# A change to a kernel

A Trainium2 kernel in raw Bass. Each change is traced through the code before it is run; then its result is given, and at the end why.

## The inputs

The reference program's inputs, by name, type and shape:

~~~text
L0_attn_X: float32 [2, 1024, 128]
L0_attn_Wq: float32 [8, 8]
L0_attn_Wk: float32 [8, 8]
L0_attn_Wv: float32 [8, 8]
L0_attn_Wo: float32 [128, 128]
L0_attn_bo: float32 [128]
L0_ffn_w_gate: float32 [128, 8]
L0_ffn_b_gate: float32 [8]
L0_ffn_W1: float32 [8, 128, 512]
L0_ffn_b1: float32 [8, 512]
L0_ffn_W2: float32 [8, 512, 128]
L0_ffn_b2: float32 [8, 128]
L1_attn_W_attn: float32 [128, 384]
L1_attn_b_attn: float32 [384]
L1_attn_W_proj: float32 [128, 128]
L1_attn_b_proj: float32 [128]
L1_attn_bias_table: float32 [32, 16]
L1_ffn_W_gate: float32 [128, 8]
L1_ffn_b_gate: float32 [8]
L1_ffn_W1: float32 [8, 128, 128]
L1_ffn_b1: float32 [8, 128]
L1_ffn_W2: float32 [8, 128, 128]
L1_ffn_b2: float32 [8, 128]
L2_attn_Wq: float32 [128, 128]
L2_attn_bq: float32 [128]
L2_attn_Wk: float32 [128, 128]
L2_attn_bk: float32 [128]
L2_attn_Wv: float32 [128, 128]
L2_attn_bv: float32 [128]
L2_attn_Wo: float32 [128, 128]
L2_attn_bo: float32 [128]
L2_ffn_w_gate: float32 [352, 128]
L2_ffn_w_up: float32 [352, 128]
L2_ffn_w_down: float32 [128, 352]
L3_attn_ln_w: float32 [128]
L3_attn_ln_b: float32 [128]
L3_attn_Wh: float32 [128, 512]
L3_attn_bh: float32 [512]
L3_attn_Wqk: float32 [128, 128]
L3_attn_bqk: float32 [128]
L3_attn_qk_w: float32 [4, 128]
L3_attn_qk_b: float32 [4, 128]
L3_attn_rel_table: float32 [32]
L3_attn_Wout: float32 [256, 128]
L3_attn_bout: float32 [128]
L3_ffn_attn_mask: bool [512, 512]
L3_ffn_Wg: float32 [128, 16]
L3_ffn_Wq: float32 [16, 128, 64]
L3_ffn_bq: float32 [16, 64]
L3_ffn_Wkv: float32 [16, 128, 128]
L3_ffn_bkv: float32 [16, 128]
L3_ffn_Wo: float32 [16, 64, 128]
L3_ffn_bo: float32 [128]
L3_ffn_ln_g: float32 [128]
L3_ffn_ln_b: float32 [128]
~~~

## The kernel

This version passes the check below. Parts that the changes do not touch are left out, as marked.

~~~python
from contextlib import ExitStack
import numpy as np
import concourse.bass as bass
from concourse import mybir
F32 = mybir.dt.float32
BF16 = mybir.dt.bfloat16
I32 = mybir.dt.int32
ALU = mybir.AluOpType
ACT = mybir.ActivationFunctionType
AX = mybir.AxisListType
P = 128
BATCH = 2
SEQ = 1024
TOK = BATCH * SEQ
NT = TOK // P
BT = SEQ // P
HEADS = 16
HD = P // HEADS
# ... lines 19 to 25 left out
VW = 32
QUAD = 4
NQUAD = BATCH * HEADS // QUAD
# ... lines 29 to 44 left out
class Order:
    def __init__(self, nc, ctx, eng, name):
        self.eng, self.sem, self.n, self.base = eng, nc.alloc_semaphore(name), 0, None
    def done(self, ins):
        self.n += 1
        ins.then_inc(self.sem, 1)
    def settle(self):
        if self.base is None:
            self.eng.wait_ge(self.sem, self.n)
        else:
            self.eng.wait_ge(self.sem, self.base + self.n)
# ... lines 56 to 67 left out
def front_phase(nc, S, name, layer, xn, loads=None):
    with nc.cleanup_on_exit(), ExitStack() as ctx:
        sb = lambda n, s, d=F32: ctx.enter_context(nc.sbuf_tensor(f"{name}_{n}", s, d))
        sem = lambda n: nc.alloc_semaphore(f"{name}_{n}")
        W = CT * P
# ... lines 73 to 87 left out
        x_loaded = [sem(f"x_loaded{c}") for c in range(CHUNKS)]
        stored = [sem(f"stored{i}") for i in range(2)]
        (weights_loaded, gate_loaded, ones_set, ones_loaded, eps_set, var_ready, std_ready, xn_ready, turned,
         copied, proj, evac, rest_ready, mid_ready, split, v_proj, v_done, v_filled, gated, shifted, exped, picked,
         totalled, total_kept, ranked, routed) = (sem(n) for n in (
# ... lines 93 to 102 left out
            which = sb("which", [P, NB])
# ... lines 104 to 153 left out
        def _(act):
# ... lines 155 to 170 left out
            for c in range(CHUNKS + 1):
# ... lines 172 to 179 left out
                for side in range(2):
# ... lines 181 to 186 left out
                    to = parts[:, k % 2, side, 0, :]
                    by = scale if side == 0 else 1.0
                    if layer == 0:
                        nc.scalar.activation(full[:, j % 2, :], ps[:, j % 3, :], ACT.Copy, scale=by)
                        nc.scalar.activation(to, ps[:, j % 3, :], ACT.Copy, scale=by).then_inc(evac, 1)
                    else:
                        bias = S.bqk[:, side:side + 1]
                        nc.scalar.activation(full[:, j % 2, :], ps[:, j % 3, :], ACT.Identity, bias=bias, scale=by)
                        nc.scalar.activation(to, ps[:, j % 3, :], ACT.Identity, bias=bias, scale=by).then_inc(evac, 1)
# ... lines 196 to 202 left out
        def _(dve):
# ... lines 204 to 217 left out
            def normalise(c):
                dve.wait_ge(std_ready, c + 1)
                own.step(nc.vector.reciprocal(rstd[:, CT * c:CT * (c + 1)], std[:, CT * c:CT * (c + 1)]))
                for t in range(CT * c, CT * (c + 1)):
                    nc.vector.tensor_scalar(xn[:, t, 0:P], S.x[:, t, :], mv[:, t, 0:1], rstd[:, t:t + 1],
                                            ALU.subtract, ALU.mult).then_inc(xn_ready, 1)
            def divide(j):
                dve.wait_ge(evac, j + 1)
                nc.vector.tensor_tensor(rest[:, j % 2, :], full[:, j % 2, :], parts[:, j // 2 % 2, j % 2, 0, :],
                                        ALU.subtract).then_inc(rest_ready, 1)
# ... lines 228 to 231 left out
            def values(k):
# ... lines 233 to 236 left out
                to = v[:, CT * k // BT, :, t:t + CT, 0:HD]
                src = pv[:, k % 2, :].rearrange("p (t h d) -> p h t d", h=HEADS, d=HD)
                if layer == 0:
                    nc.vector.tensor_copy(to, src).then_inc(v_done, 1)
                else:
                    nc.vector.tensor_tensor(to, src, S.bv[:].rearrange("p (h d) -> p h d", h=HEADS).unsqueeze(2)
                                            .to_broadcast([P, HEADS, CT, HD]), ALU.add).then_inc(v_done, 1)
            def route():
# ... lines 245 to 264 left out
                nc.vector.tensor_tensor(xn[:, :, P], mx[:, 1, :], mx[:, 4, :], ALU.mult).then_inc(routed, 1)
# ... lines 266 to 301 left out
        def _(pool):
            if first:
                nc.gpsimd.memset(ones_row[:], 1.0).then_inc(ones_set, 1)
                nc.gpsimd.memset(S.vo[:, 1:, :], 0.0).then_inc(v_filled, 1)
                pool.wait_ge(v_filled, 1)
            nc.gpsimd.memset(v[:, :, :, :, HD:HD + 1], 1.0).then_inc(v_filled, 1)
        @block.sync
        def _(sp):
            if first:
# ... lines 311 to 314 left out
                for jj in range(2):
                    sp.dma_start(S.b_still[64 * jj + ROWS:64 * jj + SROWS].rearrange("r b p t -> r (b p) t"),
                                 ones_row[:].unsqueeze(1).to_broadcast([2, 4, SEQ])).then_inc(ones_loaded, 16)
            for k in range(CHUNKS):
                to = S.stack[k // 2, :, :, :, k % 2 * W:(k % 2 + 1) * W]
# ... lines 320 to 330 left out
def unit_columns(unit, causal):
    return (512 * unit[2], min(512 * (unit[2] + 1), (unit[1] + 1) * P)) if causal else (0, SEQ)
def first_pass_starts(uses, groups, lows, causal):
# ... lines 334 to 336 left out
    before = np.cumsum([0] + cost * 3) / total
# ... lines 338 to 340 left out
    rows = LATENCY[causal]
    ahead = max(before[uses.index("turn") + 1] + rows, before[n + uses.index("late") + 1] + rows - begun[second])
# ... lines 343 to 362 stand in the diff
             for k in range(1 + h if causal else 1) for jj in range(2)]
    uses = units[:2] + ["late"] + units[2:18] + ["turn"] + units[18:]
    USES = len(uses)
    LATE, TURN = uses.index("late"), uses.index("turn")
    PAIR_END = [uses.index((pr, BT - 1, 1 if causal else 0, 1)) + 1 for pr in range(2)]
    NM, WIDE = (4, 512) if causal else (2, SEQ)
    groups = [(h, kt) for h in range(2) for kt in range(4 * h + 4 if causal else BT)]
    lows = [max(kt * P - 512 * h, 0) if causal else 0 for h, kt in groups]
    starts = first_pass_starts(uses, groups, lows, causal)
# ... lines 372 to 377 stand in the diff
    A_DMA, B_DMA = (96, 176) if causal else (64, 112)
    AROWS, BROWS = (ROWS + BT, SROWS + BT) if causal else (ROWS, SROWS)
    COLS = HALF if causal else P
    assert G % 2 == 0 and starts[0] < USES + LATE
    with nc.cleanup_on_exit(), ExitStack() as ctx:
        sb = lambda n, s, d=F32: ctx.enter_context(nc.sbuf_tensor(f"{name}_{n}", s, d))
        sem = lambda n: nc.alloc_semaphore(f"{name}_{n}")
        slot_v = sb("slot_v", [P, 2, QUAD, BT, VW])
# ... lines 386 to 388 left out
        probs = sb("probs", [P, 2, QUAD, 512])
        negmax = sb("negmax", [P, 2, 2 * BT])
        negmax2 = sb("negmax2", [P, 2 * BT])
        if weights is not None:
# ... lines 393 to 402 stand in the diff
        acc = ctx.enter_context(nc.psum_tensor(f"{name}_acc", [P, 512], F32))
        a_loaded = [sem(f"a_loaded{pr}") for pr in range(2)]
        b_loaded = [sem(f"b_loaded{buf}") for buf in range(2)]
        rows_loaded = [sem(f"rows_loaded{pr}") for pr in range(2)]
        zeroed, late_loaded, m_full, m_empty, combined, part_ready, e_full, p_full, p_empty, acc_empty = (
            sem(n) for n in ("zeroed", "late_loaded", "m_full", "m_empty", "combined", "part_ready",
                             "e_full", "p_full", "p_empty", "acc_empty"))
        if sort:
            W = P + NEAR
# ... lines 412 to 419 left out
            masks_loaded, masks_ready, masks_stored = (sem(n) for n in ("masks_loaded", "masks_ready", "masks_stored"))
            table_loaded, rel_filled, bias_parts, bias_stored, scaled = (
                sem(n) for n in ("table_loaded", "rel_filled", "bias_parts", "bias_stored", "scaled"))
            rows_cleared, expert_loaded, rows_sorted, sorted_loaded = (
                sem(n) for n in ("rows_cleared", "expert_loaded", "rows_sorted", "sorted_loaded"))
# ... lines 425 to 428 left out
        def _(sp):
# ... lines 430 to 438 left out
            def load_b(q, buf):
# ... lines 440 to 445 left out
                sp.dma_start(slot_v[:, buf].rearrange("p j t c -> p (j t c)"),
                             S.vo[:, bass.ds(q + 1, 1), :].rearrange("p o c -> p (o c)")).then_inc(b_loaded[buf], 16)
                if causal:
                    for j in range(QUAD):
                        sp.dma_start(bias_b[64 * (j % 2):64 * (j % 2 + 1), buf, j // 2],
                                     S.hankel(q * QUAD + j, None)).then_inc(b_loaded[buf], 16)
# ... lines 452 to 457 left out
            def load_masks():
# ... lines 459 to 461 left out
                for jj in range(2):
                    a, b = (slice(64 * jj + n, 64 * jj + n + BT) for n in (ROWS, SROWS))
                    sp.dma_start(S.a_moving[a], keys(2)).then_inc(masks_stored, 16)
                    sp.dma_start(S.a_still[a], mask16[:, 1:2, :].to_broadcast([BT, 2, SEQ])).then_inc(masks_stored, 16)
# ... lines 466 to 477 left out
            for q in range(NQUAD):
                if q:
                    sp.wait_ge(m_empty, NM + q * USES + (LATE + 1))
# ... lines 481 to 484 left out
                sp.wait_ge(m_empty, NM + q * USES + (TURN + 1))
# ... lines 486 to 494 left out
            sp.wait_ge(m_empty, NM + NQUAD * USES + 1)
            load_rows(NQUAD - 1, 1)
            if sort:
                load_masks()
                sp.wait_ge(bias_parts, 6)
                for copy in range(BATCH):
                    sp.dma_start(S.trow.ap()[copy * HEADS:(copy + 1) * HEADS], bparts).then_inc(bias_stored, 16)
                sp.wait_ge(bias_stored, 16 * BATCH)
                sp.wait_ge(masks_stored, 14 * 16)
        @block.gpsimd
        def _(pool):
# ... lines 506 to 513 left out
            def add_bias():
                if loads:
                    pool.wait_ge(late_loaded, 16 * len(loads))
                nc.gpsimd.tensor_tensor(S.x[:], S.x[:], S.b_row[:, layer, :].unsqueeze(1).to_broadcast([P, NT, P]),
                                        ALU.add).then_inc(biased, 1)
                pool.wait_ge(biased, 1)
            def sort_rows(tiles):
                pool.wait_ge(rows_cleared, 16)
                for t in tiles:
                    nc.gpsimd.indirect_dma_start(
                        out=S.sorted_dram, out_offset=bass.IndirectOffsetOnAxis(ap=S.slot[:, t:t + 1], axis=0),
                        in_=S.xr[:, t, :], in_offset=None).then_inc(rows_sorted, 16)
            def load_experts(experts):
                for e in experts:
# ... lines 528 to 550 stand in the diff
                load_late(slice(0, third))
# ... lines 552 to 588 stand in the diff
                pe.wait_ge(m_empty, max(NM + units_done, n + 1))
                if quads_done and causal:
# ... lines 591 to 593 left out
            def a_use(q, use):
                bank = (q * USES + use) % NM
                if uses[use] in ("late", "turn"):
                    late = uses[use] == "late"
                    transpose_maxima(q * USES + use, q * USES + (use - 2), q if late else 0, 1 if late else 0)
# ... lines 599 to 603 left out
                pe.wait_ge(m_empty, q * USES + (use + 1))
# ... lines 605 to 651 left out
            def values(q, g, buf):
# ... lines 653 to 655 left out
                pe.wait_ge(p_full, q * STEPS + (g * QUAD + QUAD + NE))
# ... lines 657 to 692 left out
            def first_pass(n, end):
                for n in range(n, end):
                    if n < NQUAD * USES:
                        yield from a_use(n // USES, n % USES)
                    elif n == NQUAD * USES:
                        transpose_maxima(n, n, NQUAD, 1)
                    elif n == NQUAD * USES + 1 and sort:
                        bias_rows()
                    elif n >= tiles_from and (n - tiles_from) % tile_every == 0 and (n - tiles_from) // tile_every < BT:
                        projected((n - tiles_from) // tile_every)
                        yield
            def projected(t):
                n = tiles_from + t
# ... lines 706 to 712 stand in the diff
                pe.wait_ge(rel_filled, 1)
                pe.wait_ge(m_empty, NQUAD * USES + 2)
                for side in range(2):
                    last = nc.tensor.matmul(mbank[0:HEADS, 1, 512 * side:512 * side + W], rel,
# ... lines 717 to 721 left out
            for q in range(NQUAD):
# ... lines 723 to 725 left out
        def _(act):
# ... lines 727 to 733 left out
            def copy_out(n):
# ... lines 735 to 737 left out
                nc.scalar.copy(S.vo[:, q, 512 * h:512 * (h + 1)], acc[:]).then_inc(acc_empty, 1)
# ... lines 739 to 750 left out
        def _(dve):
            dve.sem_inc(m_empty, NM)
            nc.vector.memset(negmax[:], 0.0).then_inc(zeroed, 1)
            if sort:
                nc.vector.memset(rel[BUCKETS:BUCKETS + 1, :], 1.0).then_inc(rel_filled, 1)
            dve.wait_ge(zeroed, 1)
            def split(index, number, loads, bank, h):
# ... lines 758 to 760 left out
                src = mbank[0:2 * BT, bank, 0:P]
                nc.vector.tensor_copy(mparts[:, h, 0, :], src).then_inc(part_ready, 1)
# ... lines 763 to 777 stand in the diff
                    elif what == "turn":
                        split(index, q * 2 + 2, q * 64 if loaded else None, (index - 1) % NM, 0)
                    else:
# ... lines 781 to 783 left out
                        to = negmax2 if k else negmax[:, qt // HTILES, :]
                        left, right = unit_columns(what, causal)
                        nc.vector.tensor_reduce(to[:, at:at + 1], mbank[:, (index - 1) % NM, 0:right - left],
# ... lines 787 to 794 left out
            if sort:
                dve.wait_ge(m_full, NQUAD * USES + 2)
                nc.vector.tensor_copy(brow, mbank[0:HEADS, 1, 0:W]).then_inc(bias_parts, 1)
# ... lines 798 to 806 left out
                nc.vector.tensor_copy(bparts[:, 3, :], mbank[0:HEADS, 1, 512:512 + W]).then_inc(bias_parts, 1)
# ... lines 808 to 812 left out
                for at, by in ((0, 1.0), (2, 1.0 / GROUP), (4, 1.0), (6, 1.0 / GROUP)):
                    nc.vector.tensor_scalar(S.aff3[:, at:at + 2], S.aff3_raw[:, at:at + 2], by, None, ALU.mult
# ... lines 815 to 818 left out
            if weights is not None:
                own = Order(nc, ctx, dve, f"{name}_dve")
                for i in range(2):
                    part = weights[:, i * blocks * FP4:(i + 1) * blocks * FP4]
# ... lines 823 to 830 stand in the diff
            dve.wait_ge(m_empty, NM + NQUAD * USES + 1 + BT)
def expert_of(nc, S, b, engine):
    return nc.values_load(S.expert_at[0:1, b:b + 1], engines=(engine,), min_val=0, max_val=EXPERTS - 1,
                          skip_runtime_bounds_check_because="the routing clamps it to the experts there are")
def experts_and_projection(nc, S, name):
    BETWEEN = [9, 12, 15, 18]
    YB = 6
    with nc.cleanup_on_exit(), ExitStack() as ctx:
        sb = lambda n, s, d=F32: ctx.enter_context(nc.sbuf_tensor(f"{name}_{n}", s, d))
        sem = lambda n: nc.alloc_semaphore(f"{name}_{n}")
        xT = sb("xT", [P, 2, P])
        hid = sb("hid", [P, 2, MLP, P])
        raw = sb("raw", [P, 2, P])
# ... lines 844 to 859 stand in the diff
        block = ctx.enter_context(nc.Block())
        piece = lambda e, at, n: S.expert[:, bass.ds(e, 1), at:at + n].rearrange("p o c -> p (o c)")
# ... lines 862 to 864 left out
        def _(pe):
# ... lines 866 to 870 left out
            def hidden(b):
                pe.wait_ge(x_ready, b + 1)
                pe.wait_ge(w_ready, b + 1)
# ... lines 874 to 888 left out
            def project(i):
                if i >= 2:
                    pe.wait_ge(added, i - 1)
                if i == 0:
                    pe.wait_ge(divided, 1)
                project_tile(nc, S, 0, BT + i, pr[:, i % 2, 0:P]).then_inc(product, 1)
# ... lines 895 to 923 left out
        def _(dve):
            nc.vector.tensor_copy(token[:], S.sorted[:, :, P + 1]).then_inc(tokens_ready, 1)
            at = {}
            def take_weights(b):
# ... lines 928 to 930 left out
                nc.vector.tensor_copy(own[:, b % 3, :], piece(at[b], 0, OUT_W)).then_inc(w_ready, 1)
# ... lines 932 to 936 left out
            def project(i):
                dve.wait_ge(product, i + 1)
                nc.vector.tensor_tensor(S.x[:, BT + i, :], pr[:, i % 2, 0:P], S.x[:, BT + i, :], ALU.add
                                        ).then_inc(added, 1)
            def result(b):
# ... lines 942 to 948 left out
                nc.vector.tensor_scalar(y[:, b % YB, :], raw[:, b % 2, :], S.sorted[:, b, P:P + 1], None,
                                        ALU.mult).then_inc(y_ready, 1)
            take_weights(0)
# ... lines 952 to 958 stand in the diff
                    take(b + 2)
                if b in BETWEEN:
                    project(BETWEEN.index(b))
# ... lines 962 to 968 stand in the diff
            for i in range(4):
                dve.wait_ge(returned[i], 16)
                part = slice(i * NT // 4, (i + 1) * NT // 4)
                nc.vector.tensor_tensor(S.x[:, part, :], S.x[:, part, :], back[:, part, :], ALU.add).then_inc(summed, 1)
            dve.wait_ge(summed, 4)
        @block.gpsimd
        def _(pool):
            pool.wait_ge(tokens_ready, 1)
            for b in range(NB):
                pool.wait_ge(y_ready, b + 1)
                nc.gpsimd.indirect_dma_start(
# ... lines 980 to 994 stand in the diff
                sp.wait_ge(sent[i], 16 * ((NB - 1 - i) // YB + 1))
            for i in range(4):
# ... lines 997 to 1002 left out
def moe_phase(nc, S, name, w_gate, gate_bias, w1, b1, w2, b2):
# ... lines 1004 to 1010 left out
    with nc.cleanup_on_exit(), ExitStack() as ctx:
        sb = lambda n, s, d=F32: ctx.enter_context(nc.sbuf_tensor(f"{name}_{n}", s, d))
        sem = lambda n: nc.alloc_semaphore(f"{name}_{n}")
        logit, tie, pick, left, pick2, w = (
            sb(n, [P, NT, E]) for n in ("logit", "tie", "pick", "left", "pick2", "w"))
        mx = sb("mx", [P, 4, NT])
# ... lines 1017 to 1031 stand in the diff
             "gated", "w_ready", "w_turned", "wT_ready", "w_stored", "wE_loaded", "h_full", "h_done", "y_full",
             "b_full", "b_empty", "added"))
        block = ctx.enter_context(nc.Block())
        @block.tensor
        def _(pe):
# ... lines 1037 to 1046 left out
            def output(i):
                c, e = pairs[i]
                pe.wait_ge(h_done, i + 1)
                if i >= 2:
                    pe.wait_ge(added, CT * (i - 1))
# ... lines 1052 to 1064 left out
            def project(k):
                if k:
                    pe.wait_ge(projected, k)
                else:
                    pe.wait_ge(divided, 1)
                for t in range(CT):
                    last = project_tile(nc, S, 1, BT + CT * k + t, pr[:, t * P:(t + 1) * P])
                last.then_inc(product, 1)
            hidden(0)
            for i in range(len(pairs)):
# ... lines 1075 to 1079 left out
                if i == 0:
                    pe.wait_ge(w_ready, 1)
# ... lines 1082 to 1086 left out
        def _(act):
            for i, (c, e) in enumerate(pairs):
                if i >= 2:
                    act.wait_ge(y_full, i - 1)
                act.wait_ge(h_full, i + 1)
                nc.scalar.activation(hid[:, i % 2, :], hp[:, i % HB, :], ACT.Relu, bias=b1[:, e:e + 1]
# ... lines 1093 to 1108 stand in the diff
            sp.dma_start(S.w_dram.rearrange("e (t p) -> t e p", p=P), wT[:]).then_inc(w_stored, 16)
            sp.wait_ge(w_stored, 16)
# ... lines 1111 to 1113 left out
        def _(dve):
            own = Order(nc, ctx, dve, f"{name}_dve")
            spread = lambda a: a.unsqueeze(2).to_broadcast([P, NT, E])
            def best(i, src, out):
                own.step(nc.vector.tensor_reduce(mx[:, i, :], src[:], AX.X, ALU.max))
                own.step(nc.vector.tensor_tensor(tie[:], src[:], spread(mx[:, i, :]), ALU.is_ge))
                own.step(nc.vector.tensor_tensor(tie[:], tie[:], S.falling[:].unsqueeze(1).to_broadcast([P, NT, E]),
# ... lines 1121 to 1129 stand in the diff
            best(0, logit, pick)
            own.step(nc.vector.scalar_tensor_tensor(left[:], pick[:], -3e38, logit[:], ALU.mult, ALU.add))
            best(2, left, pick2)
            own.step(nc.vector.tensor_tensor(pick[:], pick[:], pick2[:], ALU.add))
            nc.vector.tensor_tensor(w[:], logit[:], pick[:], ALU.mult).then_inc(w_ready, 1)
            dve.wait_ge(w_ready, 1)
# ... lines 1136 to 1138 left out
            for i, (c, e) in enumerate(pairs):
                dve.wait_ge(y_full, i + 1)
                if (c, e) == (2, 0):
                    dve.wait_ge(projected, len(PROJECT))
                for t in range(CT):
                    if done >= CT:
                        dve.wait_ge(added, done - CT + 1)
# ... lines 1146 to 1149 left out
                    last.then_inc(added, 1)
                if i in PROJECT:
                    k = PROJECT.index(i)
                    part = S.x[:, BT + CT * k:BT + CT * (k + 1), :]
                    dve.wait_ge(product, k + 1)
                    nc.vector.tensor_tensor(part, part, pr[:].rearrange("p (t c) -> p t c", c=P), ALU.add
                                            ).then_inc(projected, 1)
                if e == E - 1:
                    dve.wait_ge(b_full, c + 1)
                    part = S.x[:, CT * c:CT * (c + 1), :]
                    dve.wait_ge(added, done)
# ... lines 1161 to 1186 left out
def second_phase(nc, S, name):
# ... lines 1188 to 1191 left out
    W = CT * P
    HALF = NT * P // 2
    with nc.cleanup_on_exit(), ExitStack() as ctx:
        sb = lambda n, s, d=F32: ctx.enter_context(nc.sbuf_tensor(f"{name}_{n}", s, d))
        sem = lambda n: nc.alloc_semaphore(f"{name}_{n}")
# ... lines 1197 to 1231 left out
        (eps_set, ones_set, var_ready, std_ready, xn_ready, tp_full, tp_empty, q_full, q_expo, q_relu, q_ready, k_full,
         z_ready, k_expo, k_relu, k_ready, v_full, v_ready, kv_full, kv_taken, state_ready, biased, xu_ready, xq_ready,
         o_full, den_ready, r_ready, y_ready, y_turned, y_copied, product, moved,
         gu, siluted, h_ready, rounded, hq_ready, h_turned, h_copied, down, added) = (
            sem(n) for n in (
# ... lines 1237 to 1247 left out
        def _(pe):
# ... lines 1249 to 1320 left out
            def project_y(g):
# ... lines 1322 to 1327 left out
                last.then_inc(product, 1)
# ... lines 1329 to 1343 left out
            def project_down(t):
                pe.wait_ge(h_copied, t + 1)
                if t >= 2:
                    pe.wait_ge(added, t - 1)
# ... lines 1348 to 1382 left out
            pe.wait_ge(kv_taken, BATCH)
# ... lines 1384 to 1392 left out
        def _(act):
# ... lines 1394 to 1421 left out
            def take_y(g):
                act.wait_ge(y_turned, g + 1)
                if g >= 2:
                    act.wait_ge(product, g - 1)
# ... lines 1426 to 1469 left out
        def _(pool):
            spread = lambda a: a.unsqueeze(2).to_broadcast([P, a.shape[1], FP4])
            for c in range(CHUNKS):
                s = slice(CT * c, CT * (c + 1))
                nc.gpsimd.tensor_tensor(xb[:, s], S.x[:, s], S.b_row[:, 5, :].unsqueeze(1).to_broadcast([P, CT, P]),
                                        ALU.add).then_inc(biased, 1)
            for i in range(2):
                pool.wait_ge(xu_ready, i + 1)
                nc.gpsimd.tensor_tensor(fp4_wide(xq[:, i * HALF:(i + 1) * HALF]), fp4_wide(tmp["u"][:]),
                                        spread(tmp["big"][:]), ALU.mult).then_inc(xq_ready, 1)
            for g in range(NG):
# ... lines 1481 to 1483 left out
                nc.gpsimd.tensor_tensor(fp4_wide(hq[:, g % 2, :]), fp4_wide(turns[g % 2]["u"][:]),
                                        spread(turns[g % 2]["big"][:]), ALU.mult).then_inc(hq_ready, 1)
        @block.vector
        def _(dve):
# ... lines 1488 to 1498 left out
            for c in range(CHUNKS):
                dve.wait_ge(std_ready, c + 1)
                own.step(V.reciprocal(rstd[:, CT * c:CT * (c + 1)], std[:, CT * c:CT * (c + 1)]))
                for t in range(CT * c, CT * (c + 1)):
                    V.tensor_scalar(S.xn[:, t, :], S.x[:, t, :], mv[:, t, 0:1], rstd[:, t:t + 1],
                                    ALU.subtract, ALU.mult).then_inc(xn_ready, 1)
# ... lines 1505 to 1519 left out
            def keys(b):
# ... lines 1521 to 1528 left out
                V.tensor_tensor(state[:, b, 0:P], raw[:], S.same_head[:], ALU.mult).then_inc(state_ready, 1)
# ... lines 1530 to 1541 left out
            def divide(i):
                own.step(V.tensor_tensor(fp4_wide(u), fp4_wide(src(i)), spread(inv), ALU.mult))
                own.step(V.tensor_scalar(magic.bitcast(I32), u.bitcast(I32), 0x7F800000, None, ALU.bitwise_and))
                own.step(V.tensor_scalar(magic, magic, 1.0, 1.5 * 2.0 ** 22, ALU.max, ALU.mult))
# ... lines 1546 to 1548 left out
            def average(g):
                dve.wait_ge(o_full, g + 1)
                o = lq[:, g % 2, 0:G * (P + HEADS)].rearrange("p (t c) -> p t c", t=G)
                V.tensor_scalar(den[:, g % 2], o[:, :, P:P + HEADS], 1e-6, None, ALU.max).then_inc(den_ready, 1)
# ... lines 1553 to 1617 left out
def third_phase(nc, S, name, out):
    with nc.cleanup_on_exit(), ExitStack() as ctx:
        sb = lambda n, s, d=F32: ctx.enter_context(nc.sbuf_tensor(f"{name}_{n}", s, d))
        sem = lambda n: nc.alloc_semaphore(f"{name}_{n}")
        W = CT * P
# ... lines 1623 to 1665 left out
        def _(sp):
# ... lines 1667 to 1669 left out
            sp.dma_start(b_rev[:], bass.AP(S.row3_dram.tensor, 0, [[1, P], [1, P]])).then_inc(rev_loaded, 16)
            to = out.rearrange("b (t p) c -> p (b t) c", p=P)
            for t in range(0, NT, 2):
                sp.wait_ge(added, t + 2)
                sp.dma_start(to[:, t:t + 2, :], S.x[:, t:t + 2, :]).then_inc(written, 16)
            sp.wait_ge(written, 16 * NT // 2)
        @block.tensor
        def _(pe):
# ... lines 1678 to 1739 left out
            def project_out(t):
                pe.wait_ge(gated_ready, t + 1)
                if t >= 2:
                    pe.wait_ge(added, t - 1)
# ... lines 1744 to 1829 left out
        def _(pool):
# ... lines 1831 to 1833 left out
            for c in range(CHUNKS):
                s = slice(CT * c, CT * (c + 1))
                spread = lambda a: a.unsqueeze(1).to_broadcast([P, CT, P])
                nc.gpsimd.tensor_tensor(zg[:, s], z[:, s], spread(S.row3[:, 0, :]), ALU.mult).then_inc(side, 1)
# ... lines 1838 to 1843 left out
        def _(dve):
# ... lines 1845 to 1858 left out
            for c in range(CHUNKS):
# ... lines 1860 to 1865 left out
                for t in range(CT * c, CT * (c + 1)):
                    nc.vector.tensor_scalar(z[:, t, :], S.x[:, t, :], mv[:, t, 0:1], rstd[:, 1, t:t + 1],
                                            ALU.subtract, ALU.mult).then_inc(z_ready, 1)
# ... lines 1869 to 1885 left out
            for c in range(CHUNKS):
                add_bias(2 * c)
                dve.wait_ge(pq_empty, 3 * c + 1)
                for dst, i in ((quad_q, 0), (quad_k, 2), (lin_q, 1)):
                    nc.vector.tensor_scalar(dst[:, chunk(c)], qk[:, c % 2, :], S.aff3[:, i:i + 1],
                                            S.aff3[:, 4 + i:5 + i], ALU.mult, ALU.add).then_inc(quad_ready, 1)
# ... lines 1892 to 1906 left out
            def add(t):
# ... lines 1908 to 1910 left out
                nc.vector.tensor_tensor(S.x[:, t, :], pp[:, t % 2, 0:P], S.x[:, t, :], ALU.add).then_inc(added, 1)
            weights(0)
            for t in range(NT + 1):
                if t + 1 < NT:
                    weights(t + 1)
                if t < NT:
# ... lines 1917 to 1919 left out
                    nc.vector.tensor_tensor(gated[:, t % 2], po[:, t % 2, 0:HIDDEN].rearrange("p (j c) -> p j c", c=P),
                                            gate[:, :, tile(t)], ALU.mult).then_inc(gated_ready, 1)
# ... lines 1922 to 1933 left out
    return np.concatenate([table, turned], axis=1)
# ... lines 1935 to 2025 left out
def network(nc, I, out, layers=(0, 1, 2, 3)):
    with ExitStack() as ctx:
        sb = lambda n, s, d=F32: ctx.enter_context(nc.sbuf_tensor(n, s, d))
        S = Store()
        S.x = sb("x", [P, NT, P])
        S.xn = sb("xn", [P, NT, P])
        S.xnT = sb("xnT", [P, TOK])
        S.ident = sb("ident", [P, P])
        S.anti32 = sb("anti32", [P, P])
        S.anti = sb("anti", [P, P], BF16)
        S.b_row = sb("b_row", [P, 6, P])
        S.b2col = sb("b2col", [P, 1])
        S.same_head = sb("same_head", [P, P])
        S.head_of = sb("head_of", [P, HEADS])
        S.wfp = sb("wfp", [P, 6 * P + 352])
        S.bqk_raw = sb("bqk_raw", [P, 2])
        S.bqk = sb("bqk", [P, 2])
        S.wt0 = sb("wt0", [P, 3, P])
        S.wot = sb("wot", [P, 4, P])
        S.gate_w = sb("gate_w", [P, 2, EXPERTS])
        S.gate_b = sb("gate_b", [P, 2, EXPERTS])
        S.falling = sb("falling", [P, EXPERTS])
        S.b1 = sb("b1", [P, EXPERTS])
        S.ranks = sb("ranks", [P, 3 * P + 2 * EXPERTS + NT + NB])
        S.slot = sb("slot", [P, NT], I32)
        S.expert_at = sb("expert_at", [P, NB], I32)
        S.b2_1 = sb("b2_1", [EXPERTS, P])
        S.w_dram = nc.dram_tensor("w_rows", (EXPERTS, TOK), F32).ap()
        S.quad_mask = sb("quad_mask", [P, 2, P])
        S.lin_mask = sb("lin_mask", [P, P])
        S.table3 = sb("table3", [BUCKETS, 2 * P])
        S.rel3 = sb("rel3", [BUCKETS, 1])
        S.wh3 = sb("wh3", [P, 4 * P])
        S.wqk3 = sb("wqk3", [P, P])
        S.wo3 = sb("wo3", [P, 2, P])
        S.bh3 = sb("bh3", [P, HIDDEN])
        S.col3 = sb("col3", [P, 3])
        S.ln3 = sb("ln3", [P, 2])
        S.row3 = sb("row3", [P, 3, P])
        S.aff3_raw = sb("aff3_raw", [P, 8])
        S.aff3 = sb("aff3", [P, 8])
        S.row3_dram = nc.dram_tensor("row3_dram", (1, 2 * P), F32).ap()
        S.bv = S.b_row[:, 2, :]
        stack = nc.dram_tensor("stack", (BATCH, P, NP_, 2, SEQ), BF16)
        S.trow = nc.dram_tensor("trow", (BATCH * HEADS, PARTS + 1, P + NEAR), BF16)
        S.stack = stack.ap()
        S.stack_heads = S.stack.rearrange("b (h d) n s t -> (b h) (d n) (s t)", h=HEADS)
        def hankel(n, part):
            at = S.trow.ap()[bass.ds(n, 1)].offset
            W = P + NEAR
            if part is None:
                return bass.AP(S.trow, at + P - HALF, [[1, HALF], [W, PARTS], [1, NEARBY]])
            return bass.AP(S.trow, at + part * W + NEAR - NEARBY, [[1, HALF], [1, NEARBY]])
        S.hankel = hankel
        first_half = ctx.enter_context(ExitStack())
        early = lambda n, s, d=F32: first_half.enter_context(nc.sbuf_tensor(n, s, d))
        S.vo = early("vo", [P, NQUAD + 1, SEQ])
        S.a_still = early("a_still", [P, 2, SEQ], BF16)
        S.a_moving = early("a_moving", [P, 2, SEQ], BF16)
# ... lines 2085 to 2092 stand in the diff
        S.empty_rows = I["empty_rows"][:, 0:ROW]
        S.w1_1 = early("w1_1", [P, EXPERTS, P])
        S.w2_1 = early("w2_1", [P, EXPERTS, 1, P])
        layer0 = ctx.enter_context(ExitStack())
        mine = lambda n, s, d=F32: layer0.enter_context(nc.sbuf_tensor(n, s, d))
        S.xr = mine("xr", [P, NT, ROW])
        S.expert = mine("expert", [P, EXPERTS, ERW])
        S.sorted = mine("sorted", [P, NB, ROW])
        S.wqk = [[S.wt0[:, 0, :], S.wt0[:, 1, :]], [S.wa1[:, 0:P], S.wa1[:, P:2 * P]]]
        S.wv = [S.wt0[:, 2, :], S.wa1[:, 2 * P:3 * P]]
        S.buckets, S.bias_table, S.tile_masks = I["buckets"], I["L1_attn_bias_table"], I["tile_masks"]
# ... lines 2104 to 2119 left out
def kernel(**inputs):
# ... lines 2121 to 2124 left out
    given = dict(inputs)
# ... lines 2126 to 2130 left out
    given["buckets3"] = buckets3()
    given["quad_mask"], given["lin_mask"] = group_masks()
    given["head_of"] = np.ascontiguousarray(np.repeat(np.eye(HEADS, dtype=np.float32), HD, axis=0))
    given["ranks"], given["empty_rows"] = rank_tables()
    w1, b1, w2, b2 = (given.pop(f"L0_ffn_{n}") for n in ("W1", "b1", "W2", "b2"))
    given["expert_rows"] = expert_rows(w1, b1, w2, b2)
    turned = lambda n: np.asarray(given.pop(n)).T
    qkv0 = np.zeros((HEADS, HD, 3, HEADS, HD), np.float32)
    for i, n in enumerate("qkv"):
        w = turned(f"L0_attn_W{n}")
# ... lines 2141 to 2150 stand in the diff
    given["same_head"] = np.ascontiguousarray(np.kron(np.eye(HEADS), np.ones((HD, HD))).astype(np.float32))
    for name, value in given.items():
        a = np.ascontiguousarray(value)
        arrays[f"in_{name}"] = a
        args[name] = nc.dram_tensor(f"in_{name}", a.shape, mybir.dt.from_np(a.dtype), kind="ExternalInput").ap()
    out = nc.dram_tensor("out_x", (BATCH, SEQ, P), F32, kind="ExternalOutput").ap()
# ... lines 2157 to 2159 left out
~~~

## The check

Each version is built for the chip and then run in the instruction-level simulator with its race detector on. The run must end, and the outputs must be finite and agree with the reference within bounds. A version can fail by a data race, a semaphore race, a deadlock, NaN or inf, wrong values, a read of memory that it has not written, or a refusal by the build. The simulator fills memory that was never written with NaN and refuses most reads of bytes that still belong to an earlier tile.

## Change 1, to the kernel above

~~~diff
--- before.py
+++ after.py
@@ -343,20 +343,24 @@
     starts = [int(np.searchsorted(before, b + ahead - 1e-9)) for b in begun[:-1]]
     return starts + [starts[0] + n]
 def project_tile(nc, S, layer, t, out):
-    BQ = HEADS // QUAD
-    for q in range(BQ):
-        last = nc.tensor.matmul(out, S.vo[:, t // BT * BQ + q, t % BT * P:(t % BT + 1) * P],
-                                S.heads_out[:, layer, q, :], start=q == 0, stop=q == BQ - 1)
-    return last
-def gather_sums(eng, S, q, sums):
-    return eng.dma_start(sums[:], S.vo[HD:P:VW, q, :].rearrange("j (k c) -> j k c", c=VW))
+    return nc.tensor.matmul(out, S.vo[:, t // BT * (HEADS // QUAD), t % BT * P:(t % BT + 1) * P], S.heads_out[:, layer, :],
+                            start=True, stop=True)
+def gather_sums(eng, S, q):
+    i = q % (HEADS // QUAD)
+    return eng.dma_start(S.sums[VW * i:VW * (i + 1), :], S.vo[HD:P:VW, q, :].rearrange("j (k c) -> j k c", c=P))
+def gather_rows(eng, S, q):
+    i = q % (HEADS // QUAD)
+    return [eng.dma_start(S.vo[VW * j + HD * i:VW * j + HD * (i + 1), q - i, :], S.vo[VW * j:VW * j + HD, q, :])
+            for j in range(QUAD)]
 def store_inverses(eng, S, inverse):
-    return eng.dma_start(S.inverse_dram.rearrange("(p c) -> p c", c=VW), inverse[:])
+    return eng.dma_start(S.inverse_dram.rearrange("(p c) -> p c", c=P), inverse[:])
 def load_inverses(eng, S, inverses):
-    return [eng.dma_start(inverses[VW * j:VW * j + HD, :],
-                          bass.AP(S.inverse_dram.tensor, SEQ * j, [[0, HD], [1, SEQ]])) for j in range(QUAD)]
-def divide_heads(nc, S, q, inverses):
-    return nc.gpsimd.tensor_tensor(S.vo[:, q, :], S.vo[:, q, :], inverses[:], ALU.mult)
+    return [eng.dma_start(inverses[VW * j:VW * (j + 1), :],
+                          bass.AP(S.inverse_dram.tensor, SEQ * j, [[QUAD * SEQ, HEADS // QUAD], [0, HD], [1, SEQ]]))
+            for j in range(QUAD)]
+def divide_heads(nc, S, batch, inverses):
+    to = S.vo[:, batch * (HEADS // QUAD), :]
+    return nc.gpsimd.tensor_tensor(to, to, inverses[:], ALU.mult)
 def attention_phase(nc, S, name, causal, loads=(), weights=None, sort=False):
     HTILES = BT // 2
     units = [(pr, qt, k, jj) for h in range(2) for pr in range(2) for qt in range(HTILES * h, HTILES * (h + 1))
@@ -372,6 +376,7 @@
     G = len(groups)
     STEPS = QUAD * G
     NE = 3
+    BQ = HEADS // QUAD
     layer = 1 if causal else 0
     tiles_from = NQUAD * USES + (2 if sort else 1)
     tile_every = (starts[0] - (tiles_from - NQUAD * USES)) // BT
@@ -393,10 +398,10 @@
             blocks = weights.shape[1] // FP4 // 2
             fp4_tmp = {n: sb(n, [P, blocks * FP4]) for n in ("u", "magic")}
             fp4_tmp.update({n: sb(n, [P, blocks]) for n in ("inv", "big")})
-        sums, inverse = (sb(n, [P, VW]) for n in ("sums", "inverse"))
+        inverse = sb("inverse", [P, P])
         inverses = sb("inverses", [P, SEQ])
-        filled, sums_loaded, inverted, inverse_stored, inverses_loaded, divided, biased = (
-            sem(n) for n in ("filled", "sums_loaded", "inverted", "inverse_stored", "inverses_loaded", "divided", "biased"))
+        sums_loaded, rows_moved, inverted, inverse_stored, inverses_loaded, divided, biased = (
+            sem(n) for n in ("sums_loaded", "rows_moved", "inverted", "inverse_stored", "inverses_loaded", "divided", "biased"))
         mparts = sb("mparts", [2 * BT, 2, 2, P], BF16)
         mbank = ctx.enter_context(nc.psum_tensor(f"{name}_mbank", [P, NM, WIDE], F32))
         ebank = ctx.enter_context(nc.psum_tensor(f"{name}_ebank", [P, NE, 512], F32))
@@ -528,23 +533,29 @@
                     pool.dma_start(S.expert[:, e, :], S.expert_rows[e * P:(e + 1) * P]).then_inc(expert_loaded, 16)
             def gather(q):
                 pool.wait_ge(acc_empty, 2 * q + 3)
-                gather_sums(pool, S, q, sums).then_inc(sums_loaded, 16)
-            def divide(q):
-                pool.wait_ge(inverted, q + 1)
+                if q == BQ:
+                    pool.wait_ge(inverted, 1)
+                gather_sums(pool, S, q).then_inc(sums_loaded, 16)
+                if q % BQ:
+                    pool.wait_ge(sums_loaded, 16 * (q + 1))
+                    for dma in gather_rows(pool, S, q):
+                        dma.then_inc(rows_moved, 16)
+            def divide():
+                pool.wait_ge(inverted, 1)
                 store_inverses(pool, S, inverse).then_inc(inverse_stored, 16)
-                pool.wait_ge(inverse_stored, 16 * (q + 1))
+                pool.wait_ge(inverse_stored, 16)
                 for dma in load_inverses(pool, S, inverses):
                     dma.then_inc(inverses_loaded, 16)
-                pool.wait_ge(inverses_loaded, 64 * (q + 1))
-                divide_heads(nc, S, q, inverses).then_inc(divided, 1)
-                pool.wait_ge(divided, q + 1)
-            nc.gpsimd.memset(inverses[:], 1.0).then_inc(filled, 1)
-            pool.wait_ge(filled, 1)
+                pool.wait_ge(inverses_loaded, 16 * QUAD)
+                pool.wait_ge(rows_moved, 16 * QUAD * (BQ - 1))
+                divide_heads(nc, S, 0, inverses).then_inc(divided, 1)
+                pool.wait_ge(divided, 1)
             if not sort:
                 add_bias()
                 for q in range(NQUAD - 1):
                     gather(q)
-                    divide(q)
+                    if q == BQ:
+                        divide()
             else:
                 third = len(loads) // 3
                 pool.wait_ge(m_full, USES + 5)
@@ -552,37 +563,33 @@
                 pool.wait_ge(m_full, 2 * USES + 5)
                 load_late(slice(third, 2 * third))
                 gather(0)
-                divide(0)
                 pool.wait_ge(m_full, 3 * USES + 10)
                 load_late(slice(2 * third, None))
                 convert_masks()
                 add_bias()
                 gather(1)
-                divide(1)
                 pool.wait_ge(m_full, 4 * USES + 10)
                 pool.dma_start(S.sorted_dram, S.empty_rows).then_inc(rows_cleared, 16)
                 sort_rows(range(NT // 2))
                 gather(2)
-                divide(2)
                 pool.wait_ge(m_full, 5 * USES + 10)
                 load_experts(range(2))
                 sort_rows(range(NT // 2, NT))
                 gather(3)
-                divide(3)
                 pool.wait_ge(m_full, 6 * USES + 10)
                 load_experts(range(2, 5))
                 pool.wait_ge(rows_sorted, 16 * NT)
                 pool.dma_start(S.sorted[:], S.sorted_dram.rearrange("(b p) c -> p b c", p=P)).then_inc(sorted_loaded, 16)
                 gather(4)
-                divide(4)
+                divide()
                 pool.wait_ge(m_full, 7 * USES + 10)
                 load_experts(range(5, EXPERTS))
                 gather(5)
-                divide(5)
                 gather(6)
-                divide(6)
                 pool.wait_ge(sorted_loaded, 16)
                 pool.wait_ge(expert_loaded, 16 * EXPERTS)
+            pool.wait_ge(sums_loaded, 16 * (NQUAD - 1))
+            pool.wait_ge(rows_moved, 16 * QUAD * (NQUAD - 3))
         @block.tensor
         def _(pe):
             def transpose_maxima(n, units_done, quads_done, h):
@@ -706,7 +713,7 @@
                 pe.wait_ge(m_empty, NQUAD * USES + max(t + 2, NM + 1))
                 if sort and t == 0:
                     pe.wait_ge(bias_parts, 6)
-                pe.wait_ge(divided, BATCH * 2)
+                pe.wait_ge(divided, 1)
                 project_tile(nc, S, layer, t, mbank[:, n % NM, 0:P]).then_inc(m_full, 1)
             def bias_rows():
                 pe.wait_ge(table_loaded, 32)
@@ -763,15 +770,13 @@
                 dve.wait_ge(part_ready, number)
                 nc.vector.tensor_tensor(mparts[:, h, 1, :], src, mparts[:, h, 0, :],
                                         ALU.subtract).then_inc(m_empty, 1)
-            def invert(q):
-                dve.wait_ge(sums_loaded, 16 * (q + 1))
-                nc.vector.reciprocal(inverse[:], sums[:]).then_inc(inverted, 1)
+            def invert():
+                dve.wait_ge(sums_loaded, 16 * BQ)
+                nc.vector.reciprocal(inverse[:], S.sums[:]).then_inc(inverted, 1)
             def quad(q, loaded, earlier):
                 for use, what in enumerate(uses):
-                    if use == LATE + 2 and sort and q >= 3:
-                        invert(q - 3)
-                    if use == TURN + 3 and (q + 1 == NQUAD if sort else q >= 2):
-                        invert(q - 2)
+                    if use == TURN + 3 and q == BQ + 2:
+                        invert()
                     index = q * USES + (use + 1)
                     if what == "late":
                         split(index, q * 2 + 1, q * 64 - 64 if earlier else None, (index - 1) % NM, 1)
@@ -823,8 +828,6 @@
                     own.step(fp4_steps(nc, own, part, part, blocks, fp4_tmp))
             dve.wait_ge(biased, 1)
             for t in range(BT):
-                if t == 3:
-                    invert(NQUAD - 2)
                 n = tiles_from + t
                 dve.wait_ge(m_full, n + 1)
                 nc.vector.tensor_tensor(S.x[:, t, :], mbank[:, n % NM, 0:P], S.x[:, t, :], ALU.add).then_inc(m_empty, 1)
@@ -844,16 +847,16 @@
         y = sb("y", [P, YB, P])
         own = sb("own", [P, 3, OUT_W])
         token = sb("token", [P, NB], I32)
-        sums, inverse = (sb(n, [P, VW]) for n in ("sums", "inverse"))
+        inverse = sb("inverse", [P, P])
         inverses = sb("inverses", [P, SEQ])
         back = S.vo[:, 0:TOK // SEQ, :].rearrange("p q s -> p (q s)").rearrange("p (t c) -> p t c", c=P)
         bank = lambda n, k: ctx.enter_context(nc.psum_tensor(f"{name}_{n}", [P, k, 512], F32))
         tp, hp, yp = bank("tp", 1), bank("hp", 2), bank("yp", 1)
         pr = bank("pr", 2)
         (turned, x_ready, h_full, h_done, y_full, raw_ready, y_ready, tokens_ready, summed, w_ready,
-         filled, sums_loaded, inverted, inverse_stored, inverses_loaded, divided, product, added) = (
+         sums_loaded, rows_moved, inverted, inverse_stored, inverses_loaded, divided, product, added) = (
             sem(n) for n in ("turned", "x_ready", "h_full", "h_done", "y_full", "raw_ready", "y_ready",
-                             "tokens_ready", "summed", "w_ready", "filled", "sums_loaded", "inverted", "inverse_stored",
+                             "tokens_ready", "summed", "w_ready", "sums_loaded", "rows_moved", "inverted", "inverse_stored",
                              "inverses_loaded", "divided", "product", "added"))
         sent = [sem(f"sent{i}") for i in range(YB)]
         returned = [sem(f"returned{i}") for i in range(4)]
@@ -952,7 +955,6 @@
             take(0)
             take_weights(1)
             take(1)
-            nc.vector.memset(inverses[:], 1.0).then_inc(filled, 1)
             for b in range(NB):
                 if b + 2 < NB:
                     take_weights(b + 2)
@@ -962,7 +964,7 @@
                 result(b)
                 if b == 0:
                     dve.wait_ge(sums_loaded, 16)
-                    nc.vector.reciprocal(inverse[:], sums[:]).then_inc(inverted, 1)
+                    nc.vector.reciprocal(inverse[:], S.sums[:]).then_inc(inverted, 1)
             for i in range(CT, BT):
                 project(i)
             dve.wait_ge(added, BT)
@@ -980,15 +982,17 @@
                     out=S.spread_dram, out_offset=bass.IndirectOffsetOnAxis(ap=token[:, b:b + 1], axis=0),
                     in_=y[:, b % YB, :], in_offset=None).then_inc(sent[b % YB], 16)
                 if b == 5:
-                    pool.wait_ge(inverses_loaded, 64)
-                    divide_heads(nc, S, NQUAD - 1, inverses).then_inc(divided, 1)
+                    pool.wait_ge(inverses_loaded, 16 * QUAD)
+                    pool.wait_ge(rows_moved, 16 * QUAD)
+                    divide_heads(nc, S, 1, inverses).then_inc(divided, 1)
         @block.sync
         def _(sp):
-            gather_sums(sp, S, NQUAD - 1, sums).then_inc(sums_loaded, 16)
+            gather_sums(sp, S, NQUAD - 1).then_inc(sums_loaded, 16)
+            for dma in gather_rows(sp, S, NQUAD - 1):
+                dma.then_inc(rows_moved, 16)
             sp.wait_ge(inverted, 1)
             store_inverses(sp, S, inverse).then_inc(inverse_stored, 16)
             sp.wait_ge(inverse_stored, 16)
-            sp.wait_ge(filled, 1)
             for dma in load_inverses(sp, S, inverses):
                 dma.then_inc(inverses_loaded, 16)
             for i in range(YB):
@@ -1017,15 +1021,15 @@
         wT = sb("wT", [P, P])
         wE = sb("wE", [E, TOK])
         hid = sb("hid", [P, 2, CH])
-        sums, inverse = (sb(n, [P, VW]) for n in ("sums", "inverse"))
+        inverse = sb("inverse", [P, P])
         inverses = sb("inverses", [P, SEQ])
         gp = ctx.enter_context(nc.psum_tensor(f"{name}_gp", [P, 512], F32))
         bp = ctx.enter_context(nc.psum_tensor(f"{name}_bp", [P, 512], F32))
         hp = ctx.enter_context(nc.psum_tensor(f"{name}_hp", [P, HB, 512], F32))
         yp = ctx.enter_context(nc.psum_tensor(f"{name}_yp", [P, 2, 512], F32))
         pr = ctx.enter_context(nc.psum_tensor(f"{name}_pr", [P, 512], F32))
-        filled, sums_loaded, inverted, inverse_stored, inverses_loaded, divided, product, projected = (
-            sem(n) for n in ("filled", "sums_loaded", "inverted", "inverse_stored", "inverses_loaded", "divided", "product",
+        sums_loaded, rows_moved, inverted, inverse_stored, inverses_loaded, divided, product, projected = (
+            sem(n) for n in ("sums_loaded", "rows_moved", "inverted", "inverse_stored", "inverses_loaded", "divided", "product",
                              "projected"))
         (gated, w_ready, w_turned, wT_ready, w_stored, wE_loaded, h_full, h_done, y_full, b_full, b_empty,
          added) = (sem(n) for n in (
@@ -1093,16 +1097,18 @@
                                      ).then_inc(h_done, 1)
         @block.gpsimd
         def _(pool):
-            pool.wait_ge(inverses_loaded, 64)
-            divide_heads(nc, S, NQUAD - 1, inverses).then_inc(divided, 1)
+            pool.wait_ge(inverses_loaded, 16 * QUAD)
+            pool.wait_ge(rows_moved, 16 * QUAD)
+            divide_heads(nc, S, 1, inverses).then_inc(divided, 1)
             pool.wait_ge(divided, 1)
         @block.sync
         def _(sp):
-            gather_sums(sp, S, NQUAD - 1, sums).then_inc(sums_loaded, 16)
+            gather_sums(sp, S, NQUAD - 1).then_inc(sums_loaded, 16)
+            for dma in gather_rows(sp, S, NQUAD - 1):
+                dma.then_inc(rows_moved, 16)
             sp.wait_ge(inverted, 1)
             store_inverses(sp, S, inverse).then_inc(inverse_stored, 16)
             sp.wait_ge(inverse_stored, 16)
-            sp.wait_ge(filled, 1)
             for dma in load_inverses(sp, S, inverses):
                 dma.then_inc(inverses_loaded, 16)
             sp.wait_ge(wT_ready, 1)
@@ -1121,9 +1127,8 @@
                                                  ALU.mult))
                 own.step(nc.vector.tensor_reduce(mx[:, i + 1, :], tie[:], AX.X, ALU.max))
                 own.step(nc.vector.tensor_tensor(out[:], tie[:], spread(mx[:, i + 1, :]), ALU.is_equal))
-            nc.vector.memset(inverses[:], 1.0).then_inc(filled, 1)
             dve.wait_ge(sums_loaded, 16)
-            nc.vector.reciprocal(inverse[:], sums[:]).then_inc(inverted, 1)
+            nc.vector.reciprocal(inverse[:], S.sums[:]).then_inc(inverted, 1)
             dve.wait_ge(gated, 1)
             own.step(nc.vector.tensor_tensor(logit[:], gp[:, 0:NT * E].rearrange("p (t e) -> p t e", e=E),
                                              gate_bias.unsqueeze(1).to_broadcast([P, NT, E]), ALU.add))
@@ -2085,8 +2090,9 @@
         S.b_still = early("b_still", [P, 2, 2, SEQ], BF16)
         S.b_moving = early("b_moving", [P, 2, 2, 2, 512], BF16)
         S.wa1 = early("wa1", [P, 3 * P])
-        S.inverse_dram = nc.dram_tensor("inverses", (QUAD * SEQ,), F32).ap()
-        S.heads_out = early("heads_out", [P, 2, HEADS // QUAD, P])
+        S.inverse_dram = nc.dram_tensor("inverses", (HEADS * SEQ,), F32).ap()
+        S.sums = early("sums", [P, P])
+        S.heads_out = early("heads_out", [P, 2, P])
         S.sorted_dram = nc.dram_tensor("sorted_rows", (NB * P, ROW), F32).ap()
         S.spread_dram = nc.dram_tensor("spread_rows", (TOK + NB * P, P), F32).ap()
         S.expert_rows = I["expert_rows"]
@@ -2141,10 +2147,10 @@
         for h in range(HEADS):
             qkv0[h, :, i, h, :] = w
     given["qkv0"] = qkv0.reshape(P, 3, P)
-    heads_out = np.zeros((QUAD, VW, 2, HEADS // QUAD, P), np.float32)
+    heads_out = np.zeros((QUAD, HEADS // QUAD, HD, 2, P), np.float32)
     for i, w in enumerate((turned("L0_attn_Wo"), np.asarray(given.pop("L1_attn_W_proj")))):
-        heads_out[:, 0:HD, i] = w.reshape(HEADS // QUAD, QUAD, HD, P).transpose(1, 2, 0, 3)
-    given["heads_out"] = heads_out.reshape(P, 2, HEADS // QUAD, P)
+        heads_out[:, :, :, i] = w.reshape(HEADS // QUAD, QUAD, HD, P).transpose(1, 0, 2, 3)
+    given["heads_out"] = heads_out.reshape(P, 2, P)
     given["turned_weights"] = np.stack([turned(f"L2_attn_W{n}") for n in "qkvo"], axis=1)
     given["L1_ffn_b1"] = turned("L1_ffn_b1")
     given["L3_attn_qk"] = np.concatenate([turned("L3_attn_qk_w"), turned("L3_attn_qk_b")], axis=1)
~~~

### Trace

1. Hunks in order.
 - Helpers: `project_tile` becomes one matmul from slot 0 or 4 of `S.vo`. `gather_sums` writes 32 rows of `S.sums`. New `gather_rows` packs 8-row blocks into the batch's first slot. Store, load and divide of inverses are resized per batch.
 - Attention: `BQ = 4`; `inverse` is [P, P]; `sums` and `filled` go; `rows_moved` arrives; `gather`, `divide` and `invert` are rewritten; the pool's schedule gets one `divide()`, two end waits; `projected` waits `divided, 1`.
 - Experts and MoE: same renames, `rows_moved`, no memset of `inverses`, divide of batch 1.
 - Network: `inverse_dram` has 16*1024 elements, `S.sums` is [P, P], `S.heads_out` is [P, 2, P]; the host array is rearranged.

2. Layout of the packed rows. Quad i of a batch holds heads 4i+j, member j on partitions 32j..32j+7, sum on 32j+8. `gather_rows` sends slot q rows 32j..32j+7 to rows 32j+8i..32j+8i+7 of slot q-i. For q=1 these are rows 8..15 of slot 0; q=3 gives rows 24..31; q=7 gives rows 24..31 of slot 4. With rows 0..7 in place, all 32 rows per member are filled. The host array is (j, i, d, layer, out) after `transpose(1, 0, 2, 3)`, so partition 32j+8i+d carries the weights of head 4i+j, element d. The contraction matches.

3. Layout of the sums. The source is 4 partitions × 8 × 128, the destination 32 × 128, so row 32i+8j+k, column c is head 4i+j at position 128k+c. `store_inverses` puts it at (32i+8j+k)*128+c = (4i+j)*1024+128k+c. `load_inverses` starts at 1024j and steps 4096 over i, 0 over d, 1 over position, landing on row 32j+8i+d. The last index is 1024*3+4096*3+1023 = 16383, inside 16384. All 128 rows of `inverses` are written, so the removed fill of 1.0 has no reader left, nor has `sp.wait_ge(filled, 1)`. Differing dimension counts on the two sides were already used: the old `gather_sums` paired [128, 32] with [4, 32, 32].

4. Row 8 of slot 0 is the sum of quad 0, and quad 1's packing overwrites it. Can the overwrite come before the sum has been read? DMAs on one queue are not ordered, the Trainium skill states, so what helps here is a full count. `gather(1)` issues its sum DMA, then does `pool.wait_ge(sums_loaded, 16 * (q + 1))` = 32. Only two DMAs can have incremented by then, so 32 means both landed. For q=5 the wait is 96 with exactly six issued, so `gather_sums(4)` has read row 8 of slot 4. For q=7 rows 24..31 are targeted, not row 8, and the sum read is from slot 7. That wait closes the question.

5. `S.sums` is reused by the second batch. `gather(4)` writes rows 0..31, which the DVE reads in `invert`. The line `if q == BQ: pool.wait_ge(inverted, 1)` precedes that DMA. It also keeps the fifth increment out of `dve.wait_ge(sums_loaded, 16 * BQ)`: only gathers 0..3 can supply the 64. In the expert and MoE phases rows 0..95 come from gathers 4..6, landed by `pool.wait_ge(sums_loaded, 16 * (NQUAD - 1))` = 112, and rows 96..127 from the sync queue's DMA, awaited at 16. Every row read by the reciprocal is written.

6. Counts of `rows_moved`: gathers 1, 2, 3 give 3*4*16 = 192, the value `divide` awaits, and gather 5 is issued only after `divide`. At the end gathers 1, 2, 3, 5, 6 give 320 = 64*(8-3). The later phases have four DMAs, 64. `inverses_loaded` is 64 from four loads.

7. Can the new wait in `gather(4)` deadlock? The DVE inverts at quad 6, use `TURN + 3` (22 of 34 without causality; causal has 50 uses). It needs gathers 0..3. With `sort`, `gather(3)` follows `m_full` 5*USES+10 and `acc_empty` 9, meaning quad 3 has been copied out. `starts[0] < USES + LATE` puts the end of quad 3's second pass before first-pass position 5*USES+LATE, which is earlier than 6*USES+22. The DVE has emptied those banks before it stops at `invert`, and ACT's copies do not wait for it there in any printed line. The pool work before `gather(3)` (late loads, mask conversion, row sorting) depends on counts below quad 6. Without `sort`, `add_bias` and gathers 0..3 run straight on. So `inverted` arrives, `divide` runs, and `pe.wait_ge(divided, 1)` stands only in `projected`, after all first-pass uses. The removed `invert(NQUAD - 2)` at t=3 leaves no waiter: the phase now uses one `inverted` count only.

8. Other accesses to the slots. `load_b(q)` reads slot q+1, and ACT writes slot q. Slot 4 is packed from gather 5 on, long after `load_b(3)`, which is ordered through ACT's copy of quad 4 and `acc_empty`. `gather(q)` waits `acc_empty` 2q+3, unchanged. Divide of batch 0 touches slot 0 only, after rows, sums and inverses have landed. In the experts `back` covers slots 0 and 1; packing now uses 7 and 4, and the attention pool's end waits finish all reads of slot 1.

9. Stale data: in the second layer the padding columns of `v` may hold old outputs, giving finite rubbish in rows 9..31. Formerly zero weights cancelled it. Now those weights are not zero; is it exposed? Step 2 shows rows 8..31 of slots 0 and 4 are all overwritten before the divide, and slots 1..3 and 5..7 are no longer projected.

10. Later phases: the pool waits both `inverses_loaded` 64 and `rows_moved` 64 before dividing slot 4; the PE waits `divided, 1` and projects tiles t>=8, slot 4. In MoE each tile is a lone start/stop matmul to disjoint columns of `pr`; clearing bits leaves data. GpSimd operands are SBUF. Space shrinks: `heads_out` loses 3072 bytes per partition, against 512 for `S.sums` and 256 net per phase. The load of `heads_out` is left out.

11. Weighing. No fault was found. The riskiest access is the packing write over the sum row of a batch's first slot, closed by the wait at `16 * (q + 1)`; next is the reuse of `S.sums`, closed by `inverted`. The forecast is a pass, with the unseen load of `heads_out` and exact second-pass pacing as residual doubt.

Verdict before the run: it passes the check (chance of passing: 86 in 100).

### Result

The version passed the check. It also gave the right result on a Trainium2 chip.

## Why change 1 passed

A near version failed with a semaphore race:

~~~text
SemaphoreRace: Pool (I-7893) waits for semaphore $100 a1_sums_loaded >= 16, which can be met by Pool (I-7889) (incremented it to 16) and also by Pool (I-7891) (incremented it to 32): on hardware the wait may pass after either.
~~~

From that version to this one:

~~~diff
--- before.py
+++ after.py
@@ -538,5 +538,5 @@
                 gather_sums(pool, S, q).then_inc(sums_loaded, 16)
                 if q % BQ:
-                    pool.wait_ge(sums_loaded, 16 * (q - q % BQ + 1))
+                    pool.wait_ge(sums_loaded, 16 * (q + 1))
                     for dma in gather_rows(pool, S, q):
                         dma.then_inc(rows_moved, 16)
~~~

The easiest place to break is row 8 of a batch's first slot. `gather_sums` for quad 0 reads rows 8, 40, 72 and 104 of slot 0, and `gather_rows` for quad 1 writes rows 32j+8 to 32j+15 of the same slot. Both are DMAs issued from Pool, and the Trainium skill's DMA page says nothing orders DMAs across the 16 engines, over which their packets may be spread, and that the full count on a completion semaphore does order them.

`pool.wait_ge(sums_loaded, 16 * (q + 1))` gives 32 at q=1. Only `gather(0)` and `gather(1)` have been issued by then, so 32 needs both sum reads complete. At q=5 the value is 96, with exactly six issued.

The near version waited for `16 * (q - q % BQ + 1)`, which is 16 at q=1. Two sum DMAs of 16 each were then outstanding. The message says the wait for `a1_sums_loaded >= 16` can be met by I-7889 or by I-7891. These are the sum DMAs of quads 0 and 1: only `gather` increments this semaphore, and the counts 16 and 32 mark its first two DMAs. The DMA page warns of the same thing: a later DMA's increments can fill an earlier one's count. The overwrite of quad 0's sums could then come early. The near version was not run on a chip.

The rule comes from the message and that page.

The trace in hindsight. The forecast was right. Step 4 decided it: it found that packing quad 1 overwrites the sum row of quad 0, and closed it with the count 32, which only two issued DMAs can make, and 96 for q=5. The near version differs in just that line. Step 5 rightly closed the reuse of `S.sums` with `pool.wait_ge(inverted, 1)`. The figures 16384, 192, 320, 112, 22 of 34 and 50 hold on recount. Step 7's pacing and step 8's claim on `load_b(3)` rested partly on left-out lines; the pass settles both in the simulator, as well as the unseen load of `heads_out`.

To carry over. When a change makes a DMA overwrite rows that an earlier DMA on the same queue reads, check that the wait between them asks for the total of every DMA issued so far on that semaphore, unless the increments left out are ordered after the counted ones, since otherwise a smaller count can be filled by the later one.
